# TensorE warm-up matmuls ahead of the first node-aggregation phase

A Trainium2 kernel in raw Bass, reviewed for correctness before it was run.

## The reference

~~~python
import numpy as np
import jax
import jax.numpy as jnp
def _softmax(x, axis=-1):
    return jax.nn.softmax(x, axis=axis)
def _gelu(x):
    return jax.nn.gelu(x, approximate=True)
def _silu(x):
    return jax.nn.silu(x)
def _sigmoid(x):
    return jax.nn.sigmoid(x)
def _layernorm(x, axis=-1, eps=1e-05):
    m = jnp.mean(x, axis=axis, keepdims=True)
    v = jnp.var(x, axis=axis, keepdims=True)
    return (x - m) / jnp.sqrt(v + eps)
def _scatter_add(tgt, idx, src, axis=0):
    return tgt.at[idx].add(src)
def _segment_sum(src, seg, n):
    return jax.ops.segment_sum(src, seg, n)
kernel_name = 'mk_gnn_resnorm_d2_gnn_r8_15daa0'
def setup_inputs(seed: int=0):
    np.random.seed(seed)
    _w = jnp.asarray
    def _rec_inputs():
        import jax
        import jax.numpy as jnp
        _gk = jax.random.key(seed)
        x = -0.0002117 + 1 * jax.random.normal(jax.random.fold_in(_gk, 1), (12500, 256), jnp.float32)
        src = jax.random.randint(jax.random.fold_in(_gk, 2), (200000,), 0, 12500, jnp.int32)
        dst = jax.random.randint(jax.random.fold_in(_gk, 3), (200000,), 0, 12500, jnp.int32)
        _o = jnp.argsort(dst, stable=True)
        src = src[_o]
        dst = dst[_o]
        edge_weight = jax.random.uniform(jax.random.fold_in(_gk, 12), (200000,), jnp.float32, 0.0, 0.999998)
        return (x, src, dst, edge_weight)
    x, src, dst, edge_weight = _rec_inputs()
    def _L0_gnn_setup():
        import jax, jax.numpy as jnp
        import numpy as np
        N, D_DIM, K, R = (12500, 256, 4, 16)
        E_RAND = 200000
        ETA, LAM, C = (0.5, 0.1, 0.5)
        key = jax.random.key(seed)
        k1, k2, k3, k4 = jax.random.split(key, 4)
        Z = jax.random.normal(k1, (N, D_DIM), jnp.float32)
        U = jax.random.normal(k2, (K, D_DIM, R), jnp.float32) / np.float32(np.sqrt(D_DIM))
        Dmat = jax.random.normal(k3, (D_DIM, D_DIM), jnp.float32) / np.float32(np.sqrt(D_DIM))
        head_w = jnp.ones((K,), jnp.float32) / K
        rnd = jax.random.randint(k4, (2, E_RAND), 0, N)
        loops = jnp.stack([jnp.arange(N), jnp.arange(N)])
        edge_index = jnp.concatenate([rnd, loops], axis=1)
        return {'Z': Z, 'U': U, 'Dmat': Dmat, 'head_w': head_w, 'edge_index': edge_index}
    _L0_gnn_all = _L0_gnn_setup()
    _L0_gnn_in = {k: v for k, v in _L0_gnn_all.items() if k in ('U', 'Dmat', 'head_w')}
    del _L0_gnn_all
    def _L1_gnn_setup():
        import jax, jax.numpy as jnp
        import numpy as np
        N = 12500
        E = 37500
        D = 256
        def _mean_aggregate(x, edge_index, num_nodes):
            src, dst = (edge_index[0], edge_index[1])
            msgs = x[src]
            summed = jax.ops.segment_sum(msgs, dst, num_segments=num_nodes)
            counts = jax.ops.segment_sum(jnp.ones((edge_index.shape[1],), x.dtype), dst, num_segments=num_nodes)
            return summed / jnp.maximum(counts, 1.0)[:, None]
        key = jax.random.key(seed)
        k1, k2, k3, k4, k5, k6 = jax.random.split(key, 6)
        x = jax.random.normal(k1, (N, D), dtype=jnp.float32)
        edge_index = jax.random.randint(k2, (2, E), 0, N, dtype=jnp.int64)
        edge_weight = jax.random.uniform(k3, (E,), dtype=jnp.float32)
        lim = 1.0 / np.sqrt(D)
        W_l = jax.random.uniform(k4, (D, D), dtype=jnp.float32, minval=-lim, maxval=lim)
        b_l = jax.random.uniform(k5, (D,), dtype=jnp.float32, minval=-lim, maxval=lim)
        W_r = jax.random.uniform(k6, (D, D), dtype=jnp.float32, minval=-lim, maxval=lim)
        return {'x': x, 'edge_index': edge_index, 'edge_weight': edge_weight, 'W_l': W_l, 'b_l': b_l, 'W_r': W_r}
    _L1_gnn_all = _L1_gnn_setup()
    _L1_gnn_in = {k: v for k, v in _L1_gnn_all.items() if k in ('W_l', 'b_l', 'W_r')}
    del _L1_gnn_all
    return {'x': x, 'src': src, 'dst': dst, 'edge_weight': edge_weight, 'L0_gnn_U': _L0_gnn_in['U'], 'L0_gnn_Dmat': _L0_gnn_in['Dmat'], 'L0_gnn_head_w': _L0_gnn_in['head_w'], 'L1_gnn_W_l': _L1_gnn_in['W_l'], 'L1_gnn_b_l': _L1_gnn_in['b_l'], 'L1_gnn_W_r': _L1_gnn_in['W_r']}
def reference(x, src, dst, edge_weight, L0_gnn_U, L0_gnn_Dmat, L0_gnn_head_w, L1_gnn_W_l, L1_gnn_b_l, L1_gnn_W_r):
    import jax
    import jax.numpy as jnp
    def _L0_gnn_ref(Z, U, Dmat, head_w, edge_index):
        import jax, jax.numpy as jnp
        import numpy as np
        N, D_DIM, K, R = (12500, 256, 4, 16)
        E_RAND = 200000
        ETA, LAM, C = (0.5, 0.1, 0.5)
        src, dst = (edge_index[0], edge_index[1])
        scale = np.float32(np.sqrt(R))
        ZU = jnp.einsum('nd,kdr->knr', Z, U)
        zs = ZU[:, src, :]
        zd = ZU[:, dst, :]
        logits = (zs * zd).sum(-1) / scale
        seg_max = jax.vmap(lambda l: jax.ops.segment_max(l, dst, num_segments=N))(logits)
        exp_l = jnp.exp(logits - seg_max[:, dst])
        seg_sum = jax.vmap(lambda e: jax.ops.segment_sum(e, dst, num_segments=N))(exp_l)
        alpha = exp_l / (seg_sum[:, dst] + 1e-16)
        weighted = alpha[..., None] * zs
        agg = jax.vmap(lambda w_: jax.ops.segment_sum(w_, dst, num_segments=N))(weighted)
        w = jax.nn.softmax(head_w)
        ssa = jnp.einsum('k,knr,kdr->nd', w, agg, U)
        Z_half = (1.0 - C) * Z + C * ssa
        DZ = Z_half @ Dmat.T
        residual = Z_half - DZ @ Dmat
        grad_step = Z_half + ETA * (residual @ Dmat)
        return jax.nn.relu(grad_step - ETA * LAM)
    def _L1_gnn_ref(x, edge_index, edge_weight, W_l, b_l, W_r):
        import jax, jax.numpy as jnp
        import numpy as np
        N = 12500
        E = 37500
        D = 256
        def _mean_aggregate(x, edge_index, num_nodes):
            src, dst = (edge_index[0], edge_index[1])
            msgs = x[src]
            summed = jax.ops.segment_sum(msgs, dst, num_segments=num_nodes)
            counts = jax.ops.segment_sum(jnp.ones((edge_index.shape[1],), x.dtype), dst, num_segments=num_nodes)
            return summed / jnp.maximum(counts, 1.0)[:, None]
        h = x
        agg = _mean_aggregate(x, edge_index, x.shape[0])
        out = agg @ W_l.T + b_l
        out = out + x @ W_r.T
        out = jax.nn.relu(out)
        return out + h
    edge_index = jnp.stack([src, dst])
    x = _layernorm(x + _L0_gnn_ref(x, L0_gnn_U, L0_gnn_Dmat, L0_gnn_head_w, edge_index), axis=-1)
    x = _layernorm(x + _L1_gnn_ref(x, edge_index, edge_weight, L1_gnn_W_l, L1_gnn_b_l, L1_gnn_W_r), axis=-1)
    return x
_drawn_inputs = setup_inputs
def setup_inputs(seed=0):
    import zlib
    import numpy as np
    out = dict(_drawn_inputs(seed))
    spreads = {'L0_gnn_head_w': (0.25, 0.6)}
    factors = {'L0_gnn_U': 3.195, 'L1_gnn_b_l': 4.6}
    for name, (base, spread) in spreads.items():
        noise = np.random.default_rng([zlib.crc32(name.encode()), seed]).standard_normal(out[name].shape)
        drawn = base * np.exp(spread * noise) if base else spread * noise
        out[name] = jnp.asarray(drawn.astype(out[name].dtype))
    for name, factor in factors.items():
        out[name] = (out[name] * factor).astype(out[name].dtype)
    return out
~~~

## The kernel before

This version passed the check below.

Parts that the change does not touch are left out, as marked.

~~~python
from contextlib import ExitStack
import concourse.bass as bass
from concourse import mybir
P = 128
ALU = mybir.AluOpType
ACT = mybir.ActivationFunctionType
AX_X = mybir.AxisListType.X
F32 = mybir.dt.float32
I32 = mybir.dt.int32
U32 = mybir.dt.uint32
ETA, LAM = 0.5, 0.1
STEP = ETA * LAM
MIX = 0.5
LOWEST = -1.0e38
OUT_OF_RANGE = float(1 << 20)
BF16 = mybir.dt.bfloat16
def wait(engine, semaphore, count):
    if not isinstance(count, int) or count > 0:
        engine.wait_ge(semaphore, count)
def rounds(engine, n, body):
    body(0)
    with engine.Fori(1, n) as i:
        body(i)
def gnn_kernel(nc, x, src, dst, U, Dmat, head_w, W_l, b_l, W_r, out):
    N, D = x.shape
    E, = src.shape
    H, _, R = U.shape
    F = H * R
    KD = D // P
    NB = -(-N // P)
    GB = 7
    NG = NB // GB
    GN = GB * P
    NQ = -(-GB // 2)
    PAIRS = [range(2 * q, min(2 * q + 2, GB)) for q in range(NQ)]
    NP = NB * P
    TAIL = N - (NB - 1) * P
    C = 34
    NCH = 46
    COLS = C * NCH
    EP = COLS * P
    ELAST = E - COLS * (P - 1)
    ROW = F + 2 * H
    FW = 64
    NF = E // FW
    FP = 125
    FQ = NF // FP
    S1 = 3
    CA = 24
    GC = 4
    NGC = -(-C // GC)
    LOOK = S1 * C
    NZ = 4
    assert FP * FQ == NF and FQ * FW <= C * F and CA % GC == 0 and NGC % 2 == 1 and C % GC == 2 and NG * GB == NB and NG % 2 == 0 and NCH % 2 == 0 and NG < NCH // S1 and 0 < ELAST <= COLS and NF * FW == E
    assert E <= EP and D == 2 * P
    zu_rows = nc.dram_tensor("zu_rows", (NP, F), F32, kind="Internal").ap()
    z_at_start = nc.dram_tensor("z_at_start", (EP + NP, F), F32, kind="Internal").ap()
    rows0 = nc.dram_tensor("rows0", (EP, ROW), F32, kind="Internal").ap()
    x1 = nc.dram_tensor("x1", (NP, D), F32, kind="Internal").ap()
    rows1 = nc.dram_tensor("rows1", (EP, D), F32, kind="Internal").ap()
    own = [nc.dram_tensor(f"own{k}", (NP, D), F32, kind="Internal").ap() for k in range(2)]
    with ExitStack() as ctx:
        def sb(name, shape, dt=F32):
            return ctx.enter_context(nc.sbuf_tensor("sb_" + name, shape, dt))
        def bank(name, n=1):
            return ctx.enter_context(nc.psum_tensor("ps_" + name, [P, n * 512], F32))
        def sem(name):
            return ctx.enter_context(nc.semaphore(name))
# ... lines 69 to 122 left out
        M = sb("M", [P, KD, D])
        G = sb("G", [F, D])
        WT = sb("WT", [P, 2, KD, D])
# ... lines 126 to 164 left out
        T = [T0[:, :], E0[:, :]]
        O = [O0[:, :], V0[:, 0:512]]
        B = [V0[:, 512:1024], V0[:, 1024:1536]]
        Q = [V0[:, 1536:2048], V0[:, 2048:2560]]
# ... lines 169 to 203 left out
        bg_loaded = sems("bg_loaded", 2); bg_turned = sems("bg_turned", 2); bg_copied = sems("bg_copied", 2)
        bg_made = sems("bg_made", 2); bg_out = sems("bg_out", 2); bg_done = sems("bg_done", 2)
        bg_stored = sems("bg_stored", 2)
        def slot_sems(name):
            return [sems(f"{name}{layer}_", 2) for layer in range(2)]
        n_gathered = slot_sems("n_gathered"); n_loaded = slot_sems("n_loaded"); n_stored = slot_sems("n_stored")
        agg_step = sem("agg_step"); n_idx = sems("n_idx", 2); n_scaled = sem("n_scaled"); n_turned = sems("n_turned", 2)
        n_copied = sems("n_copied", 2); n_made = sems("n_made", 2); n_taken = sems("n_taken", 2)
# ... lines 212 to 216 left out
        DA = 15
        NW = 5
# ... lines 219 to 227 left out
        def _(sp):
# ... lines 229 to 238 left out
            EVEN = 112
# ... lines 240 to 342 left out
        def _(pool):
# ... lines 344 to 370 left out
            for b in range(NB):
                gather(found[:, b, :], dst_rows, frow_i[:, b:b + 1], found_rows[b // (NB // 2)])
            def gather_zs(i, s):
                pool.wait_ge(idx_ready[s], i + 1)
                wait(pool, sums_done[s], i)
                pool.sem_inc(gate, 1)
                for j in range(C):
                    gather(zs[s][:, j, :], zu_rows, idx[s][:, j:j + 1], zs_gathered[s])
            pool.wait_ge(zu_stored, 16 * NG)
            gather_zs(0, 0)
            pool.wait_ge(nodes_known, 1)
            for q in range(NZ):
                pool.wait_ge(zero_filled[q], 16 * len(range(q, NCH, NZ)))
            for b in range(NB):
                pool.indirect_dma_start(z_at_start, bass.IndirectOffsetOnAxis(ap=scat_i[:, b:b + 1].bitcast(U32), axis=0),
                                        zu[:, b, :], None).then_inc(z_scattered, 16)
            gather(zcar0[:, :], zu_rows, dst_i[:, 1:2], zcar_loaded)
            gather_zs(0, 1)
            with pool.Fori(1, NCH // 2) as i:
                for s in range(2):
                    gather_zs(i, s)
            for s in range(2):
                pool.wait_ge(rows0_stored[s], 16 * (NCH // 2))
            pool.wait_ge(mend_dve, 1)
            gather(got[:, 0:ROW], rows0, end_i[:, 0:1], mend_dma, EP - 1)
            pool.wait_ge(mend_dve, DA)
            pool.indirect_dma_start(rows0, bass.IndirectOffsetOnAxis(ap=end_i[:, 0:1].bitcast(U32), axis=0),
                                    got[:, 0:ROW], None, bounds_check=EP - 1, oob_is_err=False
                                    ).then_inc(mend_dma, 16)
            pool.wait_ge(mend_dma, 32)
            def node_gathers(layer):
                def body(i):
                    for s in range(2):
                        g = 2 * i + s
                        pool.wait_ge(n_idx[layer], g + 1)
                        wait(pool, n_scaled if layer == 0 else n_turned[1], g - 1 if layer == 0 else NQ * (g - 1))
                        pool.sem_inc(gate, 1)
                        for b in range(GB):
                            to, table = (ng0, rows0) if layer == 0 else (ng1, rows1)
                            gather(to[s][:, b, :], table, nidx[s][:, b:b + 1], n_gathered[layer][s])
                rounds(pool, NG // 2, body)
            node_gathers(0)
            for s in range(2):
                pool.wait_ge(n_stored[0][s], 32 * (NG // 2))
            def gather_rows1(i, s):
                pool.wait_ge(idx1_ready[s], i + 1)
                wait(pool, r_stored[s], 32 * i)
                pool.sem_inc(gate, 1)
                for j in range(C):
                    gather(slot1[s][:, j, :], x1, idx[s][:, j:j + 1], r_gathered[int(j >= CA)][s])
            rounds(pool, NCH // S1, lambda i: [gather_rows1(i, s) for s in range(S1)])
            for s in range(NCH % S1):
                gather_rows1(NCH // S1, s)
            for s in range(S1):
                pool.wait_ge(r_stored[s], 32 * (NCH // S1 + (s < NCH % S1)))
            pool.wait_ge(mend_dve, DA + 1)
            gather(got[:, :], rows1, end_i[:, 0:1], mend_dma, EP - 1)
            pool.wait_ge(mend_dve, DA + 10)
            pool.indirect_dma_start(rows1, bass.IndirectOffsetOnAxis(ap=end_i[:, 0:1].bitcast(U32), axis=0),
                                    got[:, :], None, bounds_check=EP - 1, oob_is_err=False
                                    ).then_inc(mend_dma, 16)
            pool.wait_ge(mend_dma, 64)
            node_gathers(1)
        @block.tensor
        def _(pe):
            pe.wait_ge(consts_done, 6)
            def place_fences():
                pe.wait_ge(hot_made, 2)
                for c in range(FQ):
                    mm = pe.matmul(Q[0][:, 0:NB], hot_lo[:, c, :], hot_hi[:, c, :], start=(c == 0), stop=(c == FQ - 1))
                mm.then_inc(hist_made, 1)
            def count_fences():
                pe.wait_ge(hist_scanned, 2)
                pe.matmul(Q[1][:, 0:NB], below[:, :], hist[:, :], start=True, stop=False)
                pe.matmul(Q[1][:, 0:NB], ones[:, :], hist_before[:, :], start=False, stop=True
                          ).then_inc(rows_counted, 1)
            def project(i):
                if isinstance(i, int):
                    pe.wait_ge(u_loaded, 16 * H)
                for n in range(2 * NQ + 1):
                    if isinstance(i, int):
                        if n == NQ:
                            place_fences()
                        elif n == NQ + 2:
                            count_fences()
                    if n < 2 * NQ:
                        s, q = n // NQ, n % NQ
                        if q == 0:
                            pe.wait_ge(xg_loaded[s], 32 * (i + 1))
                        for j, b in enumerate(PAIRS[q]):
                            for k in range(KD):
                                mm = pe.transpose(T[n % 2][:, j * D + k * P:j * D + (k + 1) * P],
                                                  xg[s][:, b, k * P:(k + 1) * P], ident[:, :])
                        mm.then_inc(xt_made, 1)
                    if n > 0:
                        m, s, q = n - 1, (n - 1) // NQ, (n - 1) % NQ
                        if m == 0:
                            wait(pe, zu_copied, 2 * i)
                        pe.wait_ge(xt_copied, 2 * NQ * i + m + 1)
                        for j, b in enumerate(PAIRS[q]):
                            for k in range(KD):
                                mm = pe.matmul(B[s][:, b * F:(b + 1) * F],
                                               tileT[m % 2][:, j * D + k * P:j * D + (k + 1) * P], Uc[:, k, :],
                                               start=(k == 0), stop=(k == KD - 1))
                        if q == NQ - 1:
                            mm.then_inc(zu_made, 1)
            rounds(pe, NG // 2, project)
            pe.wait_ge(first_known, 1)
            pe.matmul(Q[0][:, 0:NB], shift[:, :], first[:, 0:NB], start=True, stop=False)
            pe.matmul(Q[0][:, 0:NB], wrap[:, :], first[:, 1:NB + 1], start=False, stop=True).then_inc(next_made, 1)
            for m in range(KD):
                for k in range(KD):
                    if m == 0 and k == 0:
                        pe.wait_ge(weights_loaded, 16 * NW)
                    mm = pe.matmul(O[0][:, m * D:(m + 1) * D], Dm[:, k, m * P:(m + 1) * P], Dm[:, k, :],
                                   start=(k == 0), stop=(k == KD - 1))
            mm.then_inc(w_pe, 1)
            pe.wait_ge(w_dve, 1)
            for m in range(KD):
                for k in range(KD):
                    mm = pe.matmul(O[1][:, m * D:(m + 1) * D], DtD[:, k, m * P:(m + 1) * P], Dm[:, k, :],
                                   start=(k == 0), stop=(k == KD - 1))
            mm.then_inc(w_pe, 1)
            for w in range(2):
                if w == 1:
                    pe.wait_ge(w_dve, 2)
                for k in range(KD):
                    for m in range(KD):
                        mm = pe.transpose(O[0][:, k * D + m * P:k * D + (m + 1) * P],
                                          Wraw[:, w, m, k * P:(k + 1) * P], ident[:, :])
                mm.then_inc(w_pe, 1)
            pe.wait_ge(w_dve, 6)
            for k in range(KD):
                mm = pe.matmul(O[1][0:F, 0:D], Uc[:, k, :], M[:, k, :], start=(k == 0), stop=(k == KD - 1))
            mm.then_inc(w_pe, 1)
            def background(layer):
                right_of = M if layer == 0 else WT[:, 1]
                def body(g):
                    pe.wait_ge(bg_loaded[layer], 32 * (g + 1))
                    for b in range(GB + 1):
                        if b < GB:
                            wait(pe, bg_copied[layer], GB * g + b)
                            for k in range(KD):
                                mm = pe.transpose(T[0][:, k * P:(k + 1) * P], xg[0][:, b, k * P:(k + 1) * P],
                                                  ident[:, :])
                            mm.then_inc(bg_turned[layer], 1)
                        if b > 0:
                            m = b - 1
                            o = O[0][:, 0:D]
                            wait(pe, bg_out[layer], GB * g + m)
                            if layer == 1:
                                pe.matmul(o, ones_row[:, :], bias[:, :], start=True, stop=False)
                            pe.wait_ge(bg_copied[layer], GB * g + m + 1)
                            for k in range(KD):
                                mm = pe.matmul(o, tileT[m % 2][:, k * P:(k + 1) * P], right_of[:, k, :],
                                               start=(layer == 0 and k == 0), stop=(k == KD - 1))
                            mm.then_inc(bg_made[layer], 1)
                rounds(pe, NG, body)
            pe.wait_ge(w_dve, 9 + 2 * KD)
            background(0)
            pe.wait_ge(mend_dve, 5)
            for k in range(4):
                mm = pe.transpose(T[0][0:F, k * P:(k + 1) * P], scratch[:, 512 + k * F:512 + (k + 1) * F], ident[:, :])
            mm.then_inc(mend_pe, 1)
            pe.wait_ge(mend_dve, 10)
            for k in range(3):
                mm = pe.transpose(T[1][:, k * F:(k + 1) * F], scratch[0:F, 1024 + k * (P + 1):1024 + k * (P + 1) + P],
                                  ident[0:F, 0:F])
            mm.then_inc(mend_pe, 1)
            def dense(layer):
                parts = 1 if layer == 0 else KD
                width = F if layer == 0 else P
                def body(i):
                    for s in range(2):
                        g = 2 * i + s
                        pe.wait_ge(n_scaled if layer == 0 else n_gathered[1][s],
                                   g + 1 if layer == 0 else 16 * GB * (i + 1))
                        for q in range(NQ):
                            wait(pe, n_copied[layer], NQ * (g - 1) + q + 1)
                            pe.sem_inc(gate, 1)
                            of = aggn[s] if layer == 0 else ng1[s]
                            for j, b in enumerate(PAIRS[q]):
                                for k in range(parts):
                                    mm = pe.transpose(T_of[q][0:width, j, k * P:(k + 1) * P],
                                                      of[:, b, k * width:(k + 1) * width], ident[:, :])
                            mm.then_inc(n_turned[layer], 1)
                        for q in range(NQ):
                            wait(pe, n_taken[layer], NQ * (g - 1) + q + 1)
                            if layer == 0 and q == 0:
                                pe.wait_ge(n_loaded[layer][s], 48 * (i + 1))
                            pe.wait_ge(n_copied[layer], NQ * g + q + 1)
                            for j, b in enumerate(PAIRS[q]):
                                if layer == 0:
                                    pe.matmul(O_of[q][:, j, :], ident[:, :], yg[s][:, b, :], start=True, stop=False)
                                for k in range(parts):
                                    mm = pe.matmul(O_of[q][:, j, :], turned[q][0:width, j, k * P:(k + 1) * P],
                                                   G[:, :] if layer == 0 else WT[:, 0, k, :],
                                                   start=(layer == 1 and k == 0), stop=(k == parts - 1))
                            mm.then_inc(n_made[layer], 1)
                rounds(pe, NG // 2, body)
            dense(0)
            background(1)
            pe.wait_ge(mend_dve, DA + 4)
            for k in range(KD):
                mm = pe.transpose(T[0][:, k * P:(k + 1) * P], scratch[:, 512 + k * P:512 + (k + 1) * P], ident[:, :])
            mm = pe.transpose(T[0][:, KD * P:(KD + 1) * P], scratch[:, 512 + KD * P:512 + (KD + 1) * P], ident[:, :])
            mm.then_inc(mend_pe, 1)
            pe.wait_ge(mend_dve, DA + 8)
            for k in range(KD):
                mm = pe.transpose(T[1][:, k * P:(k + 1) * P], scratch[:, 1024 + k * (P + 1):1024 + k * (P + 1) + P],
                                  ident[:, :])
            mm.then_inc(mend_pe, 1)
            dense(1)
        @block.scalar
        def _(act):
            for h in range(H):
                act.dma_start(Uc[:, :, h * R:(h + 1) * R], U[h].rearrange("(k p) r -> p k r", p=P)
                              ).then_inc(u_loaded, 16)
            z_flat = z_at_start[0:EP, :].rearrange("(p a) f -> p (a f)", p=P)
            def fill(k, q):
                wait(act, zero_filled[q], 16 * k)
                act.dma_start(z_flat[:, bass.ds((NZ * k + q) * C * F, C * F)], zero).then_inc(zero_filled[q], 16)
            act.wait_ge(zero_set, 1)
            def project(i):
                for s in range(2):
                    for q in range(NQ):
                        if q % 2 == 0:
                            fill(i, 2 * s + q // 2)
                        n, width = s * NQ + q, len(PAIRS[q]) * D
                        act.wait_ge(xt_made, 2 * NQ * i + n + 1)
                        act.copy(tileT[n % 2][:, 0:width], T[n % 2][:, 0:width]).then_inc(xt_copied, 1)
                    act.sem_inc(xg_used[s], 1)
                    act.wait_ge(zu_made, 2 * i + s + 1)
                    act.copy(zu[:, bass.ds((2 * i + s) * GB, GB), :],
                             B[s][:, 0:GB * F].rearrange("p (b f) -> p b f", f=F)).then_inc(zu_copied, 1)
            rounds(act, NG // 2, project)
            act.wait_ge(edges_loaded, 16 * 6)
            for s in range(2):
                act.copy(idx[s][:, :], src_i[:, s * C:(s + 1) * C]).then_inc(idx_ready[s], 1)
            for k in range(NG // 2, -(-NCH // NZ)):
                for q in range(min(NZ, NCH - NZ * k)):
                    fill(k, q)
            act.wait_ge(w_dve, 8)
            act.activation(hw[:, 1, :], hw[:, 0, :], ACT.Exp, bias=hws[:, 0:1]).then_inc(w_exp, 1)
            def background_step(layer, g, b):
                if b < GB:
                    act.wait_ge(bg_turned[layer], GB * g + b + 1)
                    act.copy(tileT[b % 2][:, 0:KD * P], T[0][:, 0:KD * P]).then_inc(bg_copied[layer], 1)
                if b == 0:
                    wait(act, bg_stored[layer], 16 * g)
                else:
                    act.wait_ge(bg_made[layer], GB * g + b)
                    to, o = hg[0][:, b - 1, :], O[0][:, 0:D]
                    ins = act.activation(to, o, ACT.Identity, bias=neg_step[:, 0:1]) if layer == 0 else act.copy(to, o)
                    ins.then_inc(bg_out[layer], 1)
                if b == GB:
                    act.wait_ge(bg_out[layer], GB * (g + 1))
                    act.sem_inc(bg_done[layer], 1)
            def background(layer, g):
                for b in range(GB + 1):
                    background_step(layer, g, b)
            def weights_of_edges(i, with_background):
                for s in range(2):
                    act.wait_ge(diff_done, 2 * (2 * i + s + 1))
                    wait(act, weights_read, 2 * i + s)
                    act.activation(ex_sb[:, :, :].rearrange("p h c -> p (h c)"), E0[:, H * C:2 * H * C], ACT.Exp,
                                   scale=1.0 / float(R) ** 0.5).then_inc(exp_sb_done, 1)
                    act.wait_ge(exp_sb_done, 2 * i + s + 1)
                    act.activation(E0[:, 0:2 * H * C], E0[:, 0:2 * H * C], ACT.Exp,
                                   scale=1.0 / float(R) ** 0.5).then_inc(exp_done, 1)
                    wait(act, rows0_stored[s], 16 * i)
                    act.copy(row0[s][:, :, F + H:ROW], mx[s][:, :, 1:C + 1].rearrange("p h c -> p c h")
                             ).then_inc(max_stored, 1)
                    act.wait_ge(sums_done[s], i + 1)
                    act.wait_ge(max_stored, 2 * i + s + 1)
                    act.dma_start(edge_cols(rows0, 2 * i + s), row0[s]).then_inc(rows0_stored[s], 16)
                    act.wait_ge(zs_gathered[s], 16 * C * (i + 1))
                    act.copy(idx[s][:, :], src_i[:, bass.ds((2 * i + s + 2) * C, C)]).then_inc(idx_ready[s], 1)
                    if with_background and s == 0:
                        background(0, i)
            weights_of_edges(0, True)
            with act.Fori(1, NG) as i:
                weights_of_edges(i, True)
            with act.Fori(NG, NCH // 2) as i:
                weights_of_edges(i, False)
            scale = 1.0 / float(R) ** 0.5
            act.wait_ge(mend_dve, 8)
            act.activation(scratch[0:F, 512:512 + 2 * P], scratch[0:F, 512:512 + 2 * P], ACT.Exp, scale=scale
                           ).then_inc(mend_act, 1)
            act.wait_ge(mend_dve, 13)
            act.activation(scratch[:, 512:512 + 2 * F], scratch[:, 512:512 + 2 * F], ACT.Exp, scale=scale
                           ).then_inc(mend_act, 1)
            def node_groups(layer):
                width, part = (P, F) if layer == 0 else (KD * P, P)
                def std(i, s):
                    act.wait_ge(n_mv[layer], GB * (2 * i + s + 1))
                    act.activation(rstd[s][:, :], mv[s][:, :, 1], ACT.Sqrt, bias=eps[:, 0:1]
                                   ).then_inc(n_std[layer], 1)
                def norm(i, s, b):
                    if b == 0:
                        act.wait_ge(n_rstd[layer], 2 * i + s + 1)
                        wait(act, n_stored[layer][s], 32 * i)
                    done = act.activation(normed[s][:, b, :], hg[s][:, b, :], ACT.Identity, bias=shiftm[s][:, b:b + 1],
                                          scale=rstd[s][:, b:b + 1])
                    if b == GB - 1:
                        done.then_inc(n_normed[layer], 1)
                def store(i, s, rows=P):
                    g = 2 * i + s
                    dram = x1 if layer == 0 else out
                    act.wait_ge(n_normed[layer], g + 1)
                    act.dma_start(blocks(dram, g, 0, GB - 1), normed[s][:, 0:GB - 1, :]).then_inc(n_stored[layer][s], 16)
                    act.dma_start(dram[bass.ds((g * GB + GB - 1) * P, rows), :], normed[s][0:rows, GB - 1, :]
                                  ).then_inc(n_stored[layer][s], 16)
                def body(i):
                    for s in range(2):
                        g = 2 * i + s
                        there = not isinstance(i, int) or i > 0
                        if there:
                            std(i - 1, s)
                        for q in range(NQ):
                            act.wait_ge(n_turned[layer], NQ * g + q + 1)
                            wait(act, n_made[layer], NQ * (g - 1) + q + 1)
                            n = len(PAIRS[q])
                            act.copy(turned[q][0:part, 0:n, 0:width], T_of[q][0:part, 0:n, 0:width]
                                     ).then_inc(n_copied[layer], 1)
                            if there and q > 0:
                                for b in PAIRS[q - 1]:
                                    norm(i - 1, s, b)
                        if there:
                            norm(i - 1, s, GB - 1)
                            store(i - 1, s)
                rounds(act, NG // 2, body)
                for s in range(2):
                    std(NG // 2 - 1, s)
                    for b in range(GB):
                        norm(NG // 2 - 1, s, b)
                    store(NG // 2 - 1, s, rows=P if layer == 0 or s == 0 else TAIL)
            node_groups(0)
            def keep_sums(i, s, with_background):
                c = S1 * i + s
                for g in range(NGC):
                    cols = slice(GC * g, min(GC * (g + 1), C))
                    if g < NGC - 1:
                        act.wait_ge(col_summed, c * C + GC * (g + 1) + 1)
                    else:
                        act.wait_ge(car1_saved, c + 2)
                    width = (cols.stop - cols.start) * D
                    first_word = (g % 2) * GC * D if g < NGC - 1 else 2 * GC * D
                    act.copy(slot1[s][:, cols, :],
                             V0[:, first_word:first_word + width].rearrange("p (c f) -> p c f", f=D)
                             ).then_inc(col_copied, 1)
                    if with_background and g <= GB:
                        background_step(1, i, g)
            rounds(act, NG, lambda i: [keep_sums(i, s, s == 0) for s in range(S1)])
            for c in range(S1 * NG, NCH):
                keep_sums(c // S1, c % S1, False)
            node_groups(1)
        @block.vector
        def _(dve):
            steps = [0]
            def done(ins, which=dve_step):
                steps[0] += 1
                ins.then_inc(dve_step, 1)
                dve.wait_ge(dve_step, steps[0])
            dve.memset(zero, 0.0).then_inc(zero_set, 1)
            dve.memset(dst_i[:, 1:COLS + 2], N).then_inc(pads_set, 1)
            dve.memset(dst_i[:, 0:1], -1).then_inc(pads_set, 1)
            dve.memset(src_i[:, :], 0).then_inc(pads_set, 1)
            dve.memset(last_i[:, NB:NB + 2 * GB], 0)
            dve.memset(neg_step[:, :], -ETA * LAM)
            dve.memset(eps[:, :], 1e-5)
            dve.memset(ones_row[:, :], 1.0)
            dve.memset(first[:, NB:NB + 1], float(E))
            dve.memset(ones[:, :], 1.0)
            dve.memset(hist_before[:, 0:1], 0.0)
            dve.wait_ge(iotas_done, 4)
            dve.tensor_copy(node[:, :], node_i[:, :])
            dve.tensor_copy(part[:, :], part_i[:, :])
            count = scratch[:, 512:512 + GN].bitcast(I32)
            dve.wait_ge(fences_loaded, 32)
            dve.tensor_scalar(digit[:, 0, :], fence[:, :, 0], P - 1, None, ALU.bitwise_and)
            done(dve.tensor_scalar(digit[:, 1, :], fence[:, :, 0], P.bit_length() - 1, None, ALU.logical_shift_right))
            for k, hot, wide in ((0, hot_lo, P), (1, hot_hi, NB)):
                dve.tensor_tensor(hot, count[0:FP, 0:wide].unsqueeze(1).broadcast_to([FP, FQ, wide]),
                                  digit[:, k, :].unsqueeze(2).broadcast_to([FP, FQ, wide]), ALU.is_equal
                                  ).then_inc(hot_made, 1)
            done(dve.tensor_scalar(below[:, :], count[:, 0:P], node[:, 0:1], None, ALU.is_gt))
            dve.wait_ge(hist_made, 1)
            dve.tensor_copy(hist[:, :], Q[0][:, 0:NB]).then_inc(hist_scanned, 1)
            dve.tensor_tensor_scan(hist_before[:, 1:NB], ones[:, 0:NB - 1], Q[0][:, 0:NB - 1], 0.0, ALU.mult, ALU.add
                                   ).then_inc(hist_scanned, 1)
            dve.wait_ge(rows_counted, 1)
            dve.tensor_scalar(frow[:, :], Q[1][:, 0:NB], -1.0, 0.0, ALU.add, ALU.max).then_inc(row_step, 1)
            dve.wait_ge(row_step, 1)
            dve.tensor_copy(frow_i[:, :], frow[:, :]).then_inc(rows_known, 1)
            dve.wait_ge(edges_loaded, 16 * 6)
            dve.wait_ge(edge_ends, 32)
            dve.tensor_tensor(keep[:, :], dst_i[:, 1:COLS + 1], dst_i[:, 0:COLS], ALU.is_equal)
            dve.tensor_copy(ends, col_i)
            done(dve.tensor_tensor(same, dst_i[:, 1:COLS + 1], dst_i[:, 2:COLS + 2], ALU.is_equal))
            done(dve.scalar_tensor_tensor(out=ends, in0=same, scalar=OUT_OF_RANGE, in1=ends, op0=ALU.mult,
# ... lines 772 to 905 left out
            m = [0]
            def mend(ins, read_next=True):
                m[0] += 1
                ins.then_inc(mend_dve, 1)
# ... lines 910 to 970 left out
            def next_indices(layer, i, s):
                dve.wait_ge(n_gathered[layer][s], 16 * GB * (i + 1))
                dve.tensor_copy(nidx[s][:, :], last_i[:, bass.ds((2 * i + s + 2) * GB, GB)]
                                ).then_inc(n_idx[layer], 1)
# ... lines 975 to 1106 left out
_INS = ['x', 'src', 'dst', 'L0_gnn_U', 'L0_gnn_Dmat', 'L0_gnn_head_w', 'L1_gnn_W_l', 'L1_gnn_b_l', 'L1_gnn_W_r']
def kernel(**inputs):
# ... lines 1109 to 1115 left out
    for name in _INS:
        a = _np.ascontiguousarray(inputs[name])
        arrays[f"in_{name}_dram"] = a
        args.append(nc.dram_tensor(f"in_{name}_dram", a.shape, _mybir.dt.from_np(a.dtype), kind="ExternalInput").ap())
    args.append(nc.dram_tensor("out_dram", inputs["x"].shape, _mybir.dt.float32, kind="ExternalOutput").ap())
# ... lines 1121 to 1124 left out
~~~

## The change

Before `dense(0)` the tensor engine has been idle while the edge rows were mended and the node gathers began, so its clock has dropped to the cold rate. The change adds `warm_up(14)`, which issues fourteen full-width fp32 matmuls on the resident matrix `M` into the PSUM bank `O[0]` and never reads the results. It starts once layer 0's background product has left that bank and the first node gather has landed. The array should then be warm when the real matmuls become ready.

~~~diff
--- before.py
+++ after.py
@@ -567,8 +567,14 @@
                                                    G[:, :] if layer == 0 else WT[:, 0, k, :],
                                                    start=(layer == 1 and k == 0), stop=(k == parts - 1))
                             mm.then_inc(n_made[layer], 1)
                 rounds(pe, NG // 2, body)
+            def warm_up(n):
+                pe.wait_ge(bg_out[0], GB * NG)
+                pe.wait_ge(n_gathered[0][0], 16)
+                for k in range(n):
+                    pe.matmul(O[0], M[:, 0, 0:P], M[:, :, :].rearrange("p k n -> p (k n)"), start=True, stop=True)
+            warm_up(14)
             dense(0)
             background(1)
             pe.wait_ge(mend_dve, DA + 4)
             for k in range(KD):
~~~

## The check

The check is the build for the chip, then a run in the instruction-level simulator with its race detector on. The run must end, and the outputs must be finite and agree with the reference within bounds. The ways it can end:

A. it passes
B. a data race: two accesses to the same memory (SBUF, PSUM or DRAM) that nothing orders, a PSUM bank conflict among them
C. a semaphore race: a wait that different increments can meet, or an increment or clear that is not ordered with a wait and can change what the wait sees
D. deadlock or hang: instructions wait on each other for ever, whether the build finds the cycle, the simulator stops, or the run times out
E. NaN or inf turns up in an output or on the way
F. wrong values: finite, but they differ from the reference by more than the check allows
G. a read of memory that was never written or still holds another tile's data, or an access out of bounds
H. the build refuses the kernel: no space, an operand or instruction that the hardware rules do not allow, or a check of the builder such as low-precision accumulation
I. the chip stops the program with an error

## The review, before the run

**PSUM bank `O[0]`.** The last users before the warm-up are the PE writes of `background(0)` and the ScalarE reads in `background_step`, each ending in `ins.then_inc(bg_out[layer], 1)`. That is GB = 7 increments per group over NG = 14 groups, 98 in all. `pe.wait_ge(bg_out[0], GB * NG)` waits for all 98, and they come from one engine in order. The mend transposes go to `T[0]` and `T[1]`, which are `T0` and `E0`, not `O0`. Any later reader of the bank follows `n_made`, which PE raises after the warm-up in program order. Safe as far as the shown lines go.

**Accumulation and values.** Each warm-up matmul has `start=True, stop=True`. `dense(0)` opens its own groups with `start=True` on the identity matmul, so the junk is overwritten. No value changes.

**Operands.** `M` is [128, 2, 256], so the merged view is 128 × 512 contiguous fp32. That fills exactly one 2 KiB bank and stays within the 512-column limit. The stationary `M[:, 0, 0:P]` is 128 × 128. `M` is written, and PE already waited `w_dve` for 9 + 2*KD. Safe.

**Progress.** The node gathers of layer 0 need the mend and `n_idx`. The PE part of the mend is issued before the warm-up. `dense(0)` waits next on `n_scaled`, which itself depends on those gathers, so the new wait adds no cycle.

**Semaphore `n_gathered[0][0]`, the least trusted place.** The new line is `pe.wait_ge(n_gathered[0][0], 16)`.
- In `node_gathers(0)`, the pool issues GB = 7 gathers for group 0 back to back. `gather(to[s][:, b, :], table, nidx[s][:, b:b + 1], n_gathered[layer][s])` gives all seven the same semaphore, with no wait between them.
- The semaphore therefore rises from 0 to 112 with seven DMAs in flight.
- The value 16 may be reached by gather 0 alone, by another gather, or by partial completions of several, since a DMA's 16 counts its engines one by one. The Trainium skill's page "DMA: Bandwidth & Descriptors" says that DMAs on one queue are unordered in completion and that in-flight DMAs sharing a semaphore can fill each other's count.
- The only determinate values on this semaphore are multiples of 16*GB = 112.

The rest of the kernel keeps to that rule. It waits `16 * GB * (i + 1)` on these semaphores, `16 * C * (i + 1)` on `zs_gathered`, and `16 * H` on `u_loaded`. Where it wants part of a batch, it splits the semaphore, as in `r_gathered[int(j >= CA)][s]`.

There is a second point. The gathers of group 2 raise the same semaphore again after `n_idx` ≥ 3 and `n_scaled` ≥ 1, both in step with VectorE. Neither shows that PE has passed its new wait, so later increments are unordered with it.

No data depends on this wait, because `ng0` is not read by the warm-up, so values would be correct. A detector that judges semaphore waits themselves still has an ambiguous wait to report. The pass case needs a detector that ignores waits guarding no data, or that treats pool DMAs as completing in order. The split of `r_gathered` at CA = 24 argues against the latter. Waiting for `16 * GB` would remove the ambiguity, and a dedicated semaphore or a compute-engine signal would too.

Chances: A 11%, B 3%, C 82%, D 1%, E 0.5%, F 0.5%, G 0.5%, H 1%, I 0.5%.
Forecast: C.

## The result

The version failed with a semaphore race.

~~~text
SemaphoreRace: PE (I-2967) waits for semaphore $187 n_gathered0_0 >= 16, which can be met by Pool (I-1633) (incremented it to 16) and also by Pool (I-1651) (incremented it to 112): on hardware the wait may pass after either.
~~~

## The repair

A later version passed the same check. Against the failing version:

~~~diff
--- before.py
+++ after.py
@@ -564,22 +564,22 @@
                                     pe.matmul(O_of[q][:, j, :], ident[:, :], yg[s][:, b, :], start=True, stop=False)
                                 for k in range(parts):
                                     mm = pe.matmul(O_of[q][:, j, :], turned[q][0:width, j, k * P:(k + 1) * P],
                                                    G[:, :] if layer == 0 else WT[:, 0, k, :],
                                                    start=(layer == 1 and k == 0), stop=(k == parts - 1))
                             mm.then_inc(n_made[layer], 1)
                 rounds(pe, NG // 2, body)
             def warm_up(n):
                 pe.wait_ge(bg_out[0], GB * NG)
-                pe.wait_ge(n_gathered[0][0], 16)
+                pe.wait_ge(mend_dma, 32)
                 for k in range(n):
                     pe.matmul(O[0], M[:, 0, 0:P], M[:, :, :].rearrange("p k n -> p (k n)"), start=True, stop=True)
-            warm_up(14)
+            warm_up(18)
             dense(0)
             background(1)
             pe.wait_ge(mend_dve, DA + 4)
             for k in range(KD):
                 mm = pe.transpose(T[0][:, k * P:(k + 1) * P], scratch[:, 512 + k * P:512 + (k + 1) * P], ident[:, :])
             mm = pe.transpose(T[0][:, KD * P:(KD + 1) * P], scratch[:, 512 + KD * P:512 + (KD + 1) * P], ident[:, :])
             mm.then_inc(mend_pe, 1)
             pe.wait_ge(mend_dve, DA + 8)
             for k in range(KD):
~~~

## Why

**The fault.** The cause is one added line, `pe.wait_ge(n_gathered[0][0], 16)`.

In `node_gathers(0)` the pool raises that semaphore from this loop:
- `for b in range(GB):`
- `gather(to[s][:, b, :], table, nidx[s][:, b:b + 1], n_gathered[layer][s])`

For group 0 (`i` = 0, `s` = 0) the waits stand ahead of the loop and none stands in its printed lines; the body of `gather` is left out. With GB = 7 the seven gathers take the semaphore to 16, 32, 48, 64, 80, 96 and 112.

Nothing in the lines shown orders the wait in `warm_up` against gathers two to seven. PE can reach the wait while the count is 16, while it is 112, or in between. A threshold of 16 is met in every case.

The tool names both ends: `incremented it to 16` and `incremented it to 112`. Since 112 = 16 * 7, the second is the last gather of group 0.

**Why the other waits on these semaphores stand.** Those shown ask for whole groups. `next_indices` waits `16 * GB * (i + 1)`, and the pool starts group 2 on the same slot only after `n_idx`, which VectorE raises behind that wait.

In layer 1, PE waits `16 * GB * (i + 1)` too. The pool's next group in that slot waits `n_turned[1]`, which PE raises after its own wait. In layer 0 the pool waits `n_scaled` instead, and the lines that raise it are left out.

**The repair.** The line that cures it is `pe.wait_ge(mend_dma, 32)`. In the pool's code two operations raise `mend_dma` before `node_gathers(0)`:
- The gather from `rows0` adds 16.
- The scatter back, issued after `pool.wait_ge(mend_dve, DA)`, adds 16 more and makes 32.

The next increment, to 48, is the layer 1 gather from `rows1`. It comes after `pool.wait_ge(n_stored[0][s], 32 * (NG // 2))`. The last of those stores follows ScalarE's waits on `n_made`, which PE raises in `dense(0)`, after the warm-up. So 48 cannot arrive before PE has passed its wait, and 32 is the full count of the two mend operations.

This is a real cure and not a silencing: the ambiguous threshold is gone and the new one has a definite meaning. That the scatter is issued only after the mend gather has landed rests on left-out VectorE lines. The passing run agrees with it.

**What has nothing to do with it.** The change from `warm_up(14)` to `warm_up(18)` touches no semaphore. The new trigger comes earlier in the pool's order, before the first node gather is issued, so the warm-up may begin sooner.

**Not settled.** Waiting for `16 * GB` on `n_gathered[0][0]` was not run. It would remove the ambiguity inside group 0. Group 2's increments, from 128 to 224, might still be unordered with PE's wait. The message names no increment above 112, and the lines that would decide are left out.

## On a chip

By the code shown only the start time of the warm-up would vary on a chip, and no value would change: the matmuls read `M`, not `ng0`, and `bg_out` guards the bank they write. The ambiguity itself is real there, since the Trainium skill's "DMA: Bandwidth & Descriptors" says that DMAs in flight on one semaphore can fill each other's count, so 16 need not mean that gather 0 has landed. A wait of this kind that guarded data could let stale bytes through.

## The review in hindsight

The review was right. The step that decided it was counting the seven gathers on one semaphore, "from 0 to 112 with seven DMAs in flight", and setting the threshold of 16 against the full-group counts used elsewhere. It then kept apart the harmless data and the ambiguous wait, and did not let the first excuse the second.

One claim went beyond the code: group 2's increments were called "unordered" with PE's wait because `n_idx` and `n_scaled` are "both in step with VectorE", yet the lines that raise `n_scaled` are left out. The message names only group 0's increments, so that point stays open. The forecast did not rest on it.

## What to carry to other kernels

When an added wait reuses an existing DMA semaphore, list every increment that can be outstanding at that moment, and wait only for the full count of the batch. Check also how the next increment beyond the threshold is ordered: 48 on `mend_dma` here is ordered behind the waiter. The rule holds for waits that guard no data: this one served only to time a warm-up, and the check still refused it.
